# A change to a kernel

A Trainium2 kernel in Tile for eight cores. Each change is traced through the code before it is run; then its result is given, and at the end why.

## The inputs

From the reference program:

~~~python
kernel_name = 'mk_adj_preln_d4_adj_r2_5a9217'
~~~

The reference program's inputs, by name, type and shape, before any split over the cores:

~~~text
x: bfloat16 [2048, 128]
adj: bfloat16 [2048, 2048]
L0_gnn_weight: bfloat16 [128, 128]
L0_gnn_att_weight: bfloat16 [4, 64]
L2_gnn_W: bfloat16 [3, 128, 128]
L3_gnn_W: bfloat16 [128, 128]
L3_gnn_a: bfloat16 [1, 256]
~~~

## The kernel

This version passes the check below.

~~~python
from concourse import mybir
import concourse.bass as bass
from concourse.masks import make_identity
BF = mybir.dt.bfloat16
F32 = mybir.dt.float32
OP = mybir.AluOpType
ACTF = mybir.ActivationFunctionType
AX = mybir.AxisListType
GROUPS = [list(range(8))]
H = 4
EPS = 1e-5
NW0, NW1, NW2A, NW2, NW3, NW4A, NW4, NW5A, NW5 = 6, 3, 3, 6, 9, 3, 6, 3, 8
DHELP = (1, 3, 5, 7)
def input_shard_spec():
    return {"x": (("core_a", "core_b", "hbm"), None)}
def kernel(tc, ins, outs):
    nc = tc.nc
    x, adj = ins["x"], ins["adj"]
    out = outs[0]
    nc.scalar.preload_act_table_set("natural_log_exp_and_others")
    PE, DVE, ACT = mybir.EngineType.PE, mybir.EngineType.DVE, mybir.EngineType.Activation
    with tc.sbuf_pool(name="sb", bufs=1) as sb, tc.sbuf_pool(name="wk", bufs=2) as wk, \
            tc.psum_pool(name="ps", bufs=1) as ps, tc.manual_schedule(engines={PE, DVE, ACT}):
        def psbig():
            return ps.tile([128, 2, 512], F32, name="pbig", tag="big", bufs=2)
        def psmm(shape, dt=F32):
            return ps.tile(shape, dt, name="pmm", tag="mm", bufs=2)
        def behind(ld, trig):
            tc.add_manual_dep(ld.ins, trig.ins.name, mybir.DependencyInfo(mybir.DependencyClass.Sync, mybir.DependencyReason.DATA),
                              reason="load behind the send")
        xb = sb.tile([128, 2, 128], BF, name="xb")
        nc.sync.dma_start(out=xb[:], in_=x[:, :].rearrange("(p t) f -> p t f", t=2))
        wext = sb.tile([128, 136], BF, name="wext")
        nc.scalar.dma_start(out=wext[:, 0:128], in_=ins["L0_gnn_weight"][:, :])
        attb = sb.tile([128, 4, 2, 32], BF, name="attb")
        nc.scalar.dma_start(out=attb[:].rearrange("p h s o -> p (h s o)"),
                            in_=ins["L0_gnn_att_weight"][:, :].rearrange("(u h) o -> u (h o)", u=1).to_broadcast([128, 256]))
        pid = nc.sync.partition_id()
        arow = sb.tile([128, 2, 2048], BF, name="arow")
        arv = adj[bass.ds(pid * 256, 256), :].rearrange("(p t) j -> p t j", t=2)
        for q in range(4):
            nc.sync.dma_start(out=arow[:, :, q * 512:(q + 1) * 512], in_=arv[:, :, q * 512:(q + 1) * 512])
        epst = sb.tile([128, 2], F32, name="epst")
        nc.vector.memset(epst[:, 0:1], EPS)
        nc.vector.memset(epst[:, 1:2], 1e-30)
        ones = sb.tile([128, 128], BF, name="ones")
        nc.vector.memset(ones[:], 1.0)
        ident = sb.tile([128, 128], BF, name="ident")
        make_identity(nc, ident[:])
        identf = sb.tile([128, 128], F32, name="identf")
        make_identity(nc, identf[:])
        def ln_a(src, t, st, mv):
            nc.vector.bn_stats(out=st[:, t], in_=src[:, t])
            nc.vector.bn_aggr(out=mv[:, t], in_=st[:, t])
        def ln_tiles(src, dst, ts):
            st = wk.tile([128, 2, 6], F32, name="st")
            mv = wk.tile([128, 2, 2], F32, name="mv")
            ls = wk.tile([128, 2], F32, name="ls")
            rs = wk.tile([128, 2], F32, name="rs")
            xc = wk.tile([128, 2, 128], F32, name="xc")
            lo, hi = ts[0], ts[-1] + 1
            for t in ts:
                nc.vector.bn_stats(out=st[:, t], in_=src[:, t])
            for t in ts:
                nc.vector.bn_aggr(out=mv[:, t], in_=st[:, t])
            nc.scalar.activation(ls[:, lo:hi], mv[:, lo:hi, 1], ACTF.Ln, bias=epst[:, 0:1])
            nc.scalar.activation(rs[:, lo:hi], ls[:, lo:hi], ACTF.Exp, scale=-0.5)
            for t in ts:
                nc.vector.tensor_scalar(out=xc[:, t], in0=src[:, t], scalar1=mv[:, t, 0:1], scalar2=0.0,
                                        op0=OP.subtract, op1=OP.max)
            for t in ts:
                nc.vector.tensor_scalar_mul(dst[:, t], xc[:, t], rs[:, t:t + 1])
        def allgather(every, mine):
            m = mine if len(mine.shape) == 2 else mine.rearrange("p a b -> p (a b)")
            with tc.collective(replica_groups=GROUPS, shared_outs=[every], sems=1) as cc:
                (recv,) = cc.sems
                inc = cc.remote_dma_broadcast_einops(every, m, remote_sem=recv, repeat="R p f -> S p R f")
                cc.wait_inc(recv, inc, acquire=[every])
                return cc.last_trigger
        def transpose2(src, dst):
            pt = psmm([128, 2, 128], BF)
            for t in range(2):
                nc.tensor.transpose(pt[:, t], src[:, t], ident[:])
            nc.vector.tensor_copy(dst[:], pt[:])
        def warm(n):
            pw_ = psbig()
            for _ in range(n):
                nc.tensor.matmul(pw_[:, 0], ident[:], at[:, 0].rearrange("p a b -> p (a b)"), start=True, stop=True,
                                 skip_group_check=True)
        h0 = sb.tile([128, 2, 128], BF, name="h0")
        ln_tiles(xb, h0, (0, 1))
        wa = sb.tile([128, 2, 4], F32, name="wa")
        tmp = wk.tile([128, 2, 4, 32], F32, name="watmp", bufs=1)
        nc.vector.tensor_tensor(out=tmp[:], in0=wext[:, 0:128].rearrange("p (h o) -> p h o", h=4).unsqueeze(1).to_broadcast([128, 2, 4, 32]),
                                in1=attb[:].rearrange("p h s o -> p s h o"), op=OP.mult)
        nc.vector.tensor_reduce(out=wa[:], in_=tmp[:], axis=AX.X, op=OP.add)
        nc.vector.tensor_copy(wext[:, 128:136], wa[:].rearrange("p s h -> p (s h)"))
        warep = sb.tile([128, 4, 128], BF, name="warep")
        nc.gpsimd.tensor_copy(warep[:], wa[:, 0].unsqueeze(2).to_broadcast([128, 4, 128]))
        paya = sb.tile([128, 10], F32, name="paya")
        h0T = sb.tile([128, 2, 128], BF, name="h0T")
        pt0 = psmm([128, 2, 128], BF)
        for t in range(2):
            nc.tensor.transpose(pt0[:, t], h0[:, t], ident[:])
        nc.scalar.activation(h0T[:], pt0[:], ACTF.Copy, accum_out=paya[:, 9:10])
        pwh = psmm([128, 2, 136])
        for t in range(2):
            nc.tensor.matmul(pwh[:, t], h0T[:, t], wext[:], start=(t == 0), stop=(t == 1), skip_group_check=True)
        nc.vector.tensor_copy(paya[:, 0:8].rearrange("p (t h) -> p t h", t=2), pwh[:, :, 132:136])
        nc.vector.tensor_reduce(out=paya[:, 8:9], in_=pwh[:, :, 128:136], axis=AX.XY, op=OP.max, apply_absolute_value=True)
        eva = sb.tile([128, 8, 10], F32, name="eva")
        allgather(eva[:], paya[:])
        pc = sb.tile([128, 2, 8], F32, name="pc")
        nc.vector.tensor_copy(pc[:], pwh[:, :, 128:136])
        payb = sb.tile([128, 396], BF, name="payb")
        payD = payb[:, 0:264].rearrange("p (t h o) -> p t h o", t=2, h=4)
        payC = payb[:, 264:396].rearrange("p (h o) -> p h o", h=4)
        ec = sb.tile([128, 3, 4], F32, name="ec")
        nc.scalar.activation(ec[:, 0:2], pc[:, :, 4:8], ACTF.Exp, scale=0.2)
        nc.scalar.activation(ec[:, 2], pc[:, 1, 4:8], ACTF.Exp)
        nc.scalar.copy(payD[:, :, :, 32], ec[:, 0:2])
        nc.scalar.copy(payC[:, :, 32], ec[:, 2])
        whv = pwh[:, :, 0:128].rearrange("p t (h o) -> p t h o", h=4)
        nc.vector.tensor_tensor(out=payD[:, :, :, 0:32], in0=whv, in1=ec[:, 0:2].unsqueeze(3).to_broadcast([128, 2, 4, 32]), op=OP.mult)
        nc.vector.tensor_tensor(out=payC[:, :, 0:32], in0=whv[:, 1], in1=ec[:, 2].unsqueeze(2).to_broadcast([128, 4, 32]), op=OP.mult)
        evb = sb.tile([128, 8, 396], BF, name="evb")
        trigb = allgather(evb[:], payb[:])
        rrow = sb.tile([128, 4, 256], BF, name="rrow")
        for hp in range(2):
            prr = psmm([128, 2, 256])
            for hh in range(2):
                nc.tensor.matmul(prr[:, hh], warep[:, hp * 2 + hh], h0T[:].rearrange("p t f -> p (t f)"),
                                 start=(hh == 0), stop=(hh == 1), skip_group_check=True)
            nc.scalar.activation(rrow[:, hp * 2:hp * 2 + 2], prr[:], ACTF.Exp, scale=0.8)
        at = sb.tile([128, 8, 2, 256], BF, name="at")
        mt = sb.tile([128, 8, 2, 256], BF, name="mt")
        mrow = sb.tile([128, 2, 2048], BF, name="mrow")
        diag = sb.tile([128, 2, 4, 128], BF, name="diag")
        for r in range(8):
            pt = psmm([128, 2, 256], BF)
            for tj in range(2):
                for t in range(2):
                    nc.tensor.transpose(pt[:, tj, t * 128:(t + 1) * 128],
                                        arow[:, t, r * 256 + tj:(r + 1) * 256:2], ident[:])
            if r % 2:
                nc.scalar.copy(at[:, r], pt[:])
            else:
                nc.vector.tensor_copy(at[:, r], pt[:])
            if r % 2 == 0:
                q = r // 2
                nc.vector.tensor_scalar(out=mrow[:, :, q * 512:(q + 1) * 512], in0=arow[:, :, q * 512:(q + 1) * 512],
                                        scalar1=0.0, scalar2=None, op0=OP.is_gt)
            if r in (2, 4):
                t = r // 2 - 1
                nc.vector.tensor_tensor(out=diag[:, t], in0=rrow[:, :, t * 128:(t + 1) * 128],
                                        in1=ident[:].unsqueeze(1).to_broadcast([128, 4, 128]), op=OP.mult)
            if r % 2:
                nc.vector.tensor_scalar(out=mt[:, r - 1:r + 1], in0=at[:, r - 1:r + 1], scalar1=0.0, scalar2=None, op0=OP.is_gt)
        gg = sb.tile([128, 8, 4], F32, name="gg")
        gn = sb.tile([128, 8, 4], F32, name="gn")
        nc.scalar.activation(gg[:], eva[:, :, 0:4], ACTF.Exp, scale=0.8)
        nc.scalar.activation(gn[:], eva[:, :, 4:8], ACTF.Exp, scale=-0.8)
        nc.vector.tensor_scalar(out=gn[:], in0=gn[:], scalar1=-1.0, scalar2=None, op0=OP.mult)
        pat = [ps.tile([128, 4, 96], F32, name=f"pat{t}", tag=f"acc{t}") for t in range(2)]
        pbs, ems, eas = {}, {}, {}
        def dg(R):
            pbs[R] = psbig()
            for t in range(2):
                nc.tensor.matmul(pbs[R][:, t], mrow[:, t, R * 256 + 1:(R + 1) * 256:2], diag[:, t].rearrange("p h i -> p (h i)"),
                                 start=True, stop=True, skip_group_check=True)
        def relu(R):
            ea = wk.tile([128, 4, 2, 128], BF, name="ea", bufs=3)
            eas[R] = ea
            for h in range(4):
                src = pbs[R][:, :, h * 128:(h + 1) * 128]
                if h == 3 and R in DHELP:
                    nc.vector.tensor_scalar(out=ea[:, h], in0=src, scalar1=gn[:, R, h:h + 1], scalar2=0.0, op0=OP.add, op1=OP.max)
                else:
                    nc.scalar.activation(ea[:, h], src, ACTF.Relu, bias=gn[:, R, h:h + 1])
        def vmask(R):
            ev = wk.tile([128, 4, 256], BF, name="ev", bufs=3)
            for h in range(4):
                nc.vector.tensor_scalar(out=ev[:, h], in0=rrow[:, h], scalar1=gg[:, R, h:h + 1], scalar2=1.0,
                                        op0=OP.mult, op1=OP.max)
            em = wk.tile([128, 4, 256], BF, name="em", bufs=3)
            ems[R] = em
            eng = nc.gpsimd if R % 2 == 0 else nc.vector
            eng.tensor_tensor(out=em[:], in0=ev[:], in1=mt[:, R, 0].unsqueeze(1).to_broadcast([128, 4, 256]), op=OP.mult)
        first = [True, True]
        def attD(R, last=False):
            for t in range(2):
                sl = slice(t * 128, (t + 1) * 128)
                for h in range(4):
                    nc.tensor.matmul(pat[t][:, h], ems[R][:, h, sl], evb[:, R, h * 33:h * 33 + 96],
                                     start=first[t] and h == 0, stop=last and h == 3, skip_group_check=True)
                first[t] = False
        def mpay(R):
            for t in range(2):
                sl = slice(t * 128, (t + 1) * 128)
                nc.tensor.matmul(pat[t][:, :, 0:33], mt[:, R, 1, sl], evb[:, R, 132:264].rearrange("p (h o) -> p h o", h=4),
                                 start=False, stop=False, skip_group_check=True)
        def attC(R):
            for t in range(2):
                for h in range(4):
                    o = 264 + h * 33 if h < 2 else 300
                    w = 264 + h * 33 - o
                    nc.tensor.matmul(pat[t][:, h] if w == 0 else pat[t][:, h, 0:33], eas[R][:, h, t],
                                     evb[:, R, o:o + 96] if w == 0 else evb[:, R, 264 + h * 33:264 + (h + 1) * 33],
                                     start=False, stop=False, skip_group_check=True)
        dg(0)
        dg(1)
        flg = sb.tile([128, 1], F32, name="flg")
        nc.vector.tensor_reduce(out=flg[:], in_=eva[:, :, 8], axis=AX.X, op=OP.max)
        vmask(0)
        vmask(1)
        for R in range(8):
            relu(R)
            if R + 2 < 8:
                vmask(R + 2)
            if R % 2 == 0:
                attD(R + 1)
                mpay(R)
                attC(R)
                if R + 2 < 8:
                    dg(R + 2)
            else:
                mpay(R)
                attC(R)
                if R + 2 < 8:
                    dg(R + 2)
                attD(R - 1, last=(R == 7))
        hs = sb.tile([128, 1], F32, name="hs")
        nc.vector.tensor_reduce(out=hs[:], in_=eva[:, :, 9], axis=AX.X, op=OP.add)
        hsr = sb.tile([128, 128], BF, name="hsr")
        nc.vector.tensor_scalar(out=hsr[:], in0=hs[:].to_broadcast([128, 128]), scalar1=1.0 / 2048.0, scalar2=None, op0=OP.mult)
        pmean = psmm([128, 128])
        nc.tensor.matmul(pmean[:], hsr[:], wext[:, 0:128], start=True, stop=True)
        warm(NW0)
        acol = sb.tile([128, 8, 2, 256], BF, name="acol")
        acv = adj[:, bass.ds(pid * 256, 256)].rearrange("(r p t) i -> p r t i", r=8, t=2)
        for r in range(8):
            behind(nc.sync.dma_start(out=acol[:, r], in_=acv[:, r]), trigb)
        w2 = sb.tile([128, 3, 128], BF, name="w2")
        behind(nc.sync.dma_start(out=w2[:], in_=ins["L2_gnn_W"][:, :, :].rearrange("k o c -> o k c")), trigb)
        w3 = sb.tile([128, 128], BF, name="w3")
        behind(nc.sync.dma_start(out=w3[:], in_=ins["L3_gnn_W"][:, :]), trigb)
        a3 = sb.tile([128, 2, 128], BF, name="a3")
        behind(nc.sync.dma_start(out=a3[:].rearrange("p s o -> p (s o)"), in_=ins["L3_gnn_a"][:, :].to_broadcast([128, 256])), trigb)
        x1 = sb.tile([128, 2, 128], F32, name="x1")
        h1 = sb.tile([128, 2, 128], BF, name="h1")
        emp = sb.tile([128, 2, 4], F32, name="emp")
        den = sb.tile([128, 2, 4], F32, name="den")
        att = sb.tile([128, 2, 4, 32], F32, name="att")
        me = sb.tile([128, 2, 128], F32, name="me")
        for t in range(2):
            nc.vector.tensor_scalar(out=emp[:, t], in0=pat[t][:, :, 32], scalar1=0.0, scalar2=None, op0=OP.is_equal)
            nc.vector.tensor_tensor(out=den[:, t], in0=pat[t][:, :, 32], in1=emp[:, t], op=OP.add)
        for t in range(2):
            nc.scalar.mul(me[:, t], pmean[:], emp[:, t, 0:1])
        nc.vector.reciprocal(den[:], den[:])
        for t in range(2):
            nc.vector.tensor_tensor(out=att[:, t], in0=pat[t][:, :, 0:32], in1=den[:, t].unsqueeze(2).to_broadcast([128, 4, 32]), op=OP.mult)
        nc.vector.tensor_add(x1[:], xb[:], att[:].rearrange("p t h o -> p t (h o)"))
        nc.vector.tensor_add(x1[:], x1[:], me[:])
        ln_tiles(x1, h1, (0, 1))
        ev1 = sb.tile([128, 8, 256], BF, name="ev1")
        allgather(ev1[:], h1[:])
        pdeg = psmm([128, 2, 96])
        for t in range(2):
            for c in range(16):
                nc.tensor.matmul(pdeg[:, t], acol[:, c // 2, c % 2, t::2], ones[:, 0:96],
                                 start=(t == 0 and c == 0), stop=(c == 15), skip_group_check=True)
        idg = sb.tile([128, 2], F32, name="idg")
        dz = sb.tile([128, 2], F32, name="dz")
        nc.vector.tensor_scalar(out=dz[:], in0=pdeg[:, :, 0], scalar1=0.0, scalar2=None, op0=OP.is_equal)
        nc.vector.tensor_add(idg[:], pdeg[:, :, 0], dz[:])
        nc.vector.reciprocal(idg[:], idg[:])
        nc.vector.tensor_scalar(out=dz[:], in0=dz[:], scalar1=-1.0, scalar2=1.0, op0=OP.mult, op1=OP.add)
        nc.vector.tensor_mul(idg[:], idg[:], dz[:])
        w2T = sb.tile([128, 3, 128], BF, name="w2T")
        pw = psmm([128, 3, 128], BF)
        for k in range(3):
            nc.tensor.transpose(pw[:, k], w2[:, k], ident[:])
        w2f = sb.tile([128, 3, 128], F32, name="w2f")
        nc.vector.tensor_copy(w2f[:], pw[:])
        nc.vector.tensor_sub(w2T[:, 0], w2f[:, 0], w2f[:, 2])
        nc.vector.tensor_copy(w2T[:, 1], w2f[:, 1])
        nc.vector.tensor_scalar_mul(w2T[:, 2], w2f[:, 2], 2.0)
        warm(NW1)
        x2 = sb.tile([128, 2, 128], F32, name="x2")
        h2 = sb.tile([128, 2, 128], BF, name="h2")
        for t in range(2):
            p1 = psmm([128, 128])
            for c in range(16):
                nc.tensor.matmul(p1[:], acol[:, c // 2, c % 2, t::2], ev1[:, c // 2, (c % 2) * 128:(c % 2 + 1) * 128],
                                 start=(c == 0), stop=(c == 15))
            nc.vector.scalar_tensor_tensor(out=x2[:, t], in0=p1[:], scalar=idg[:, t:t + 1], in1=x1[:, t],
                                           op0=OP.mult, op1=OP.add)
            ln_tiles(x2, h2, (t,))
        ev2 = sb.tile([128, 8, 256], BF, name="ev2")
        allgather(ev2[:], h2[:])
        h2T = sb.tile([128, 2, 128], BF, name="h2T")
        warm(NW2A)
        transpose2(h2, h2T)
        warm(NW2)
        w3a = sb.tile([128, 2], F32, name="w3a")
        tmp3 = wk.tile([128, 2, 128], F32, name="tmp3", bufs=1)
        nc.vector.tensor_tensor(out=tmp3[:], in0=w3[:].unsqueeze(1).to_broadcast([128, 2, 128]), in1=a3[:], op=OP.mult)
        nc.vector.tensor_reduce(out=w3a[:], in_=tmp3[:], axis=AX.X, op=OP.add)
        w3e = sb.tile([128, 130], BF, name="w3e")
        nc.vector.tensor_copy(w3e[:, 0:128], w3[:])
        nc.vector.tensor_copy(w3e[:, 128:130], w3a[:])
        w3r = sb.tile([128, 2, 128], BF, name="w3r")
        nc.vector.tensor_copy(w3r[:], w3a[:].unsqueeze(2).to_broadcast([128, 2, 128]))
        pT = psmm([128, 256])
        for c in range(16):
            nc.tensor.matmul(pT[:], ev2[:, c // 2, (c % 2) * 128:(c % 2 + 1) * 128], at[:, c // 2, c % 2],
                             start=(c == 0), stop=(c == 15))
        t1T = sb.tile([128, 2, 128], BF, name="t1T")
        nc.vector.tensor_copy(t1T[:, 0], pT[:, 0:128])
        nc.scalar.copy(t1T[:, 1], pT[:, 128:256])
        pV = psmm([128, 2, 128])
        for t in range(2):
            nc.tensor.matmul(pV[:, t], t1T[:, t], w2T[:, 2], start=(t == 0), stop=(t == 1), skip_group_check=True)
        v = sb.tile([128, 2, 128], BF, name="v")
        nc.vector.tensor_copy(v[:, 0], pV[:, 0])
        nc.scalar.copy(v[:, 1], pV[:, 1])
        ev3 = sb.tile([128, 8, 256], BF, name="ev3")
        allgather(ev3[:], v[:])
        x3 = sb.tile([128, 2, 128], F32, name="x3")
        h3 = sb.tile([128, 2, 128], BF, name="h3")
        p2 = [psmm([128, 128]) for t in range(2)]
        for t in range(2):
            nc.tensor.matmul(p2[t][:], h2T[:, t], w2T[:, 0], start=True, stop=False)
            nc.tensor.matmul(p2[t][:], t1T[:, t], w2T[:, 1], start=False, stop=False)
        warm(NW3)
        for t in range(2):
            for c in range(16):
                nc.tensor.matmul(p2[t][:], at[:, c // 2, c % 2, t * 128:(t + 1) * 128],
                                 ev3[:, c // 2, (c % 2) * 128:(c % 2 + 1) * 128], start=False, stop=(c == 15))
            nc.vector.tensor_add(x3[:, t], p2[t][:], x2[:, t])
            ln_tiles(x3, h3, (t,))
        warm(NW4A)
        h3T = sb.tile([128, 2, 128], BF, name="h3T")
        transpose2(h3, h3T)
        pay4 = sb.tile([128, 134], F32, name="pay4")
        h3Tf = h3T[:].rearrange("p t f -> p (t f)")
        prc = ps.tile([128, 2, 256], F32, name="prc", tag="acc0")
        for s in range(2):
            nc.tensor.matmul(prc[:, s], w3r[:, s], h3Tf, start=(s == 0), stop=(s == 1), skip_group_check=True)
        pxw = psmm([128, 2, 130])
        for t in range(2):
            nc.tensor.matmul(pxw[:, t], h3T[:, t], w3e[:], start=(t == 0), stop=(t == 1), skip_group_check=True)
        nc.scalar.activation(pay4[:, 0:128].bitcast(BF), prc[:, 0], ACTF.Exp, scale=0.99)
        sc4 = pay4[:, 128:134].rearrange("p (s t) -> p s t", s=3)
        nc.scalar.activation(sc4[:, 0], pxw[:, :, 129], ACTF.Exp)
        nc.scalar.activation(sc4[:, 1], pxw[:, :, 129], ACTF.Exp, scale=0.01)
        nc.scalar.activation(sc4[:, 2], pxw[:, :, 128], ACTF.Exp, scale=0.99)
        ev4 = sb.tile([128, 8, 134], F32, name="ev4")
        allgather(ev4[:], pay4[:])
        xw = sb.tile([128, 2, 128], BF, name="xw")
        nc.vector.tensor_copy(xw[:], pxw[:, :, 0:128])
        evx = sb.tile([128, 8, 256], BF, name="evx")
        allgather(evx[:], xw[:])
        qr3 = sb.tile([128, 256], BF, name="qr3")
        nc.scalar.activation(qr3[:], prc[:, 1], ACTF.Exp, scale=0.99)
        warm(NW4)
        def sc(R, k, t):
            return ev4[:, R, 128 + k * 2 + t:129 + k * 2 + t]
        DTAGS = {0: "arow", 1: "mrow", 2: "mt", 3: "acol", 4: "evb"}
        den3 = []
        g1 = [psbig() for _ in range(2)]
        brow = ev4[:].bitcast(BF)[:, :, 0:256]
        for c in range(16):
            if c % 2 == 0:
                dpair = sb.tile([128, 2, 8, 256], BF, name=f"den3_{c}", tag=DTAGS.get(c // 2, f"den3_{c}"))
            d = dpair[:, c % 2]
            den3.append(d)
            nc.vector.tensor_scalar(out=d, in0=brow, scalar1=sc(c // 2, 0, c % 2), scalar2=sc(c // 2, 1, c % 2),
                                    op0=OP.mult, op1=OP.max)
            for j in range(8):
                nc.tensor.matmul(g1[j // 4][:, (j % 4) // 2, (j % 2) * 256:(j % 2 + 1) * 256],
                                 d[:, j // 2, (j % 2) * 128:(j % 2 + 1) * 128], at[:, c // 2, c % 2],
                                 start=(c == 0 and j % 2 == 0), stop=(c == 15), skip_group_check=True)
        pY = ps.tile([128, 2, 128], F32, name="pY", tag="acc1")
        a3ts = {}
        def finish(R, pn, js):
            lo, n = js[0] * 256, len(js) * 256
            sl = slice(lo, lo + n)
            if R not in a3ts:
                a3ts[R] = wk.tile([128, 512], BF, name="a3t")
            sq = wk.tile([128, 512], F32, name="sq")
            nc.scalar.activation(sq[:, sl], pn, ACTF.Square)
            nc.scalar.activation(sq[:, sl], sq[:, sl], ACTF.Ln, bias=epst[:, 1:2])
            rc = wk.tile([128, 512], BF, name="rc")
            nc.scalar.activation(rc[:, sl], sq[:, sl], ACTF.Exp, scale=-1.0)
            dT = wk.tile([128, 2, 256], BF, name="dT")
            for tj in js:
                nc.vector.tensor_scalar(out=dT[:, tj], in0=qr3[:], scalar1=sc(R, 2, tj), scalar2=1.0, op0=OP.mult, op1=OP.max)
            dn = wk.tile([128, 512], BF, name="dn")
            nc.vector.tensor_tensor(out=dn[:, sl], in0=pn, in1=dT[:].rearrange("p a b -> p (a b)")[:, sl], op=OP.mult)
            nc.vector.tensor_tensor(out=a3ts[R][:, sl], in0=dn[:, sl], in1=rc[:, sl], op=OP.mult)
        def ymm(R, js):
            for tj in js:
                for t in range(2):
                    nc.tensor.matmul(pY[:, t], a3ts[R][:, tj * 256 + t * 128:tj * 256 + (t + 1) * 128],
                                     evx[:, R, tj * 128:(tj + 1) * 128],
                                     start=(R == 0 and tj == 0 and t == 0), stop=(R == 7 and tj == 1), skip_group_check=True)
        pns = {}
        for R in range(4, 8):
            pn = psmm([128, 2, 256])
            pns[R] = pn
            for tj in range(2):
                for c in range(16):
                    nc.tensor.matmul(pn[:, tj], den3[c][:, R, tj * 128:(tj + 1) * 128], at[:, c // 2, c % 2],
                                     start=(c == 0 and tj == 0), stop=(c == 15), skip_group_check=True)
                if R == 4 and tj == 0:
                    finish(0, g1[0][:, 0], (0, 1))
                if R == 4 and tj == 1:
                    finish(1, g1[0][:, 1], (0, 1))
                    ymm(0, (0, 1))
                if R == 5 and tj == 0:
                    finish(2, g1[1][:, 0], (0, 1))
                    ymm(1, (0, 1))
                if R == 5 and tj == 1:
                    finish(3, g1[1][:, 1], (0, 1))
                    ymm(2, (0, 1))
                if R == 6 and tj == 0:
                    finish(4, pns[4][:].rearrange("p a b -> p (a b)"), (0, 1))
                    ymm(3, (0, 1))
                if R == 6 and tj == 1:
                    finish(5, pns[5][:].rearrange("p a b -> p (a b)"), (0, 1))
                    ymm(4, (0, 1))
                if R == 7 and tj == 0:
                    finish(6, pns[6][:].rearrange("p a b -> p (a b)"), (0, 1))
                    finish(7, pn[:, 0], (0,))
                    ymm(5, (0, 1))
        ymm(6, (0, 1))
        finish(7, pn[:, 1], (1,))
        ymm(7, (0,))
        warm(NW5A)
        ymm(7, (1,))
        y = sb.tile([128, 2, 128], BF, name="y")
        nc.vector.tensor_scalar_mul(y[:, 0], pY[:, 0], sc4[:, 1, 0:1])
        nc.scalar.mul(y[:, 1], pY[:, 1], sc4[:, 1, 1:2])
        ev5 = sb.tile([128, 8, 256], BF, name="ev5")
        allgather(ev5[:], y[:])
        warm(NW5)
        xo = sb.tile([128, 2, 128], BF, name="xo")
        for t in range(2):
            p3 = psmm([128, 128])
            for c in range(16):
                nc.tensor.matmul(p3[:], at[:, c // 2, c % 2, t * 128:(t + 1) * 128],
                                 ev5[:, c // 2, (c % 2) * 128:(c % 2 + 1) * 128], start=(c == 0), stop=(c == 15))
            nc.vector.tensor_add(xo[:, t], p3[:], x3[:, t])
        ev6 = sb.tile([128, 8, 256], BF, name="ev6")
        allgather(ev6[:], xo[:])
        ov = out[:, :].rearrange("(r p t) f -> p r (t f)", r=8, t=2)
        nc.sync.dma_start(out=ov[:, 0:4], in_=ev6[:, 0:4])
        nc.scalar.dma_start(out=ov[:, 4:8], in_=ev6[:, 4:8])
~~~

## The check

Each version is built for the chip and then run in the instruction-level simulator with its race detector on. The run must end, and the outputs must be finite and agree with the reference within bounds. A version can fail by a data race, a semaphore race, a deadlock, NaN or inf, wrong values, a read of memory that it has not written, or a refusal by the build. The simulator fills memory that was never written with NaN and refuses most reads of bytes that still belong to an earlier tile. Tile gives a tile its slot at its first write; tiles of one tag take their slots in the order in which the code first writes them, while other ready work may be reordered; a deadlock over slots is found when the kernel is built. The race detector takes semaphore waits and drains, with what follows from them, as order. Queue order serves between TensorE's matmuls and transposes, except in the row-tile case below; on another engine it does not order a compute instruction's write after an earlier compute instruction's read, whatever the distance. It also counts as data races, when nothing orders them, two engines on one PSUM bank and 32-partition quadrant, reads included; two matmuls from different row tiles of one tiling mode into one bank and quadrant; and two Pool instructions in which different Q7 cores both read or both write the same 16 partitions, the cores being counted from each operand's start partition. A wait on an engine's compute instruction covers its earlier compute instructions. Most reads of SBUF or PSUM bytes last written under another tensor's name are refused, padding included.

## Change 1, to the kernel above

~~~diff
--- before.py
+++ after.py
@@ -11,13 +11,14 @@
 EPS = 1e-5
 NW0, NW1, NW2A, NW2, NW3, NW4A, NW4, NW5A, NW5 = 6, 3, 3, 6, 9, 3, 6, 3, 8
 DHELP = (1, 3, 5, 7)
+POOLR = (0, 2, 4, 6)
+LIM = 40.0
 def input_shard_spec():
     return {"x": (("core_a", "core_b", "hbm"), None)}
 def kernel(tc, ins, outs):
     nc = tc.nc
     x, adj = ins["x"], ins["adj"]
     out = outs[0]
-    nc.scalar.preload_act_table_set("natural_log_exp_and_others")
     PE, DVE, ACT = mybir.EngineType.PE, mybir.EngineType.DVE, mybir.EngineType.Activation
     with tc.sbuf_pool(name="sb", bufs=1) as sb, tc.sbuf_pool(name="wk", bufs=2) as wk, \
             tc.psum_pool(name="ps", bufs=1) as ps, tc.manual_schedule(engines={PE, DVE, ACT}):
@@ -35,16 +36,21 @@
         attb = sb.tile([128, 4, 2, 32], BF, name="attb")
         nc.scalar.dma_start(out=attb[:].rearrange("p h s o -> p (h s o)"),
                             in_=ins["L0_gnn_att_weight"][:, :].rearrange("(u h) o -> u (h o)", u=1).to_broadcast([128, 256]))
+        nc.scalar.preload_act_table_set("natural_log_exp_and_others")
         pid = nc.sync.partition_id()
         arow = sb.tile([128, 2, 2048], BF, name="arow")
         arv = adj[bass.ds(pid * 256, 256), :].rearrange("(p t) j -> p t j", t=2)
-        for q in range(4):
-            nc.sync.dma_start(out=arow[:, :, q * 512:(q + 1) * 512], in_=arv[:, :, q * 512:(q + 1) * 512])
+        for q in range(2):
+            for t in range(2):
+                nc.sync.dma_start(out=arow[:, t, q * 1024:(q + 1) * 1024], in_=arv[:, t, q * 1024:(q + 1) * 1024])
         epst = sb.tile([128, 2], F32, name="epst")
         nc.vector.memset(epst[:, 0:1], EPS)
         nc.vector.memset(epst[:, 1:2], 1e-30)
         ones = sb.tile([128, 128], BF, name="ones")
         nc.vector.memset(ones[:], 1.0)
+        evbf = sb.tile([128, 8 * 396 + 64], BF, name="evb")
+        nc.vector.memset(evbf[:, 8 * 396:], 0.0)
+        evb = evbf[:, 0:8 * 396].rearrange("p (r f) -> p r f", r=8)
         ident = sb.tile([128, 128], BF, name="ident")
         make_identity(nc, ident[:])
         identf = sb.tile([128, 128], F32, name="identf")
@@ -82,22 +88,42 @@
             for t in range(2):
                 nc.tensor.transpose(pt[:, t], src[:, t], ident[:])
             nc.vector.tensor_copy(dst[:], pt[:])
-        def warm(n):
+        def warm(n, src=None):
             pw_ = psbig()
             for _ in range(n):
-                nc.tensor.matmul(pw_[:, 0], ident[:], at[:, 0].rearrange("p a b -> p (a b)"), start=True, stop=True,
+                nc.tensor.matmul(pw_[:, 0], ident[:], at[:, 0].rearrange("p a b -> p (a b)") if src is None else src, start=True, stop=True,
                                  skip_group_check=True)
+        def after(a, b):
+            tc.add_manual_dep(a.ins, b.ins.name, mybir.DependencyInfo(mybir.DependencyClass.NoSync, mybir.DependencyReason.SCHED_ONLY),
+                              reason="queue order")
         h0 = sb.tile([128, 2, 128], BF, name="h0")
-        ln_tiles(xb, h0, (0, 1))
         wa = sb.tile([128, 2, 4], F32, name="wa")
         tmp = wk.tile([128, 2, 4, 32], F32, name="watmp", bufs=1)
-        nc.vector.tensor_tensor(out=tmp[:], in0=wext[:, 0:128].rearrange("p (h o) -> p h o", h=4).unsqueeze(1).to_broadcast([128, 2, 4, 32]),
+        nc.gpsimd.tensor_tensor(out=tmp[:], in0=wext[:, 0:128].rearrange("p (h o) -> p h o", h=4).unsqueeze(1).to_broadcast([128, 2, 4, 32]),
                                 in1=attb[:].rearrange("p h s o -> p s h o"), op=OP.mult)
+        st = wk.tile([128, 2, 6], F32, name="st")
+        mv = wk.tile([128, 2, 2], F32, name="mv")
+        ls = wk.tile([128, 2], F32, name="ls")
+        rs = wk.tile([128, 2], F32, name="rs")
+        xc = wk.tile([128, 2, 128], F32, name="xc")
+        for t in range(2):
+            nc.vector.bn_stats(out=st[:, t], in_=xb[:, t])
+        for t in range(2):
+            nc.vector.bn_aggr(out=mv[:, t], in_=st[:, t])
+        nc.scalar.activation(ls[:], mv[:, :, 1], ACTF.Ln, bias=epst[:, 0:1])
+        nc.scalar.activation(rs[:], ls[:], ACTF.Exp, scale=-0.5)
+        for t in range(2):
+            nc.vector.tensor_scalar(out=xc[:, t], in0=xb[:, t], scalar1=mv[:, t, 0:1], scalar2=0.0, op0=OP.subtract, op1=OP.max)
         nc.vector.tensor_reduce(out=wa[:], in_=tmp[:], axis=AX.X, op=OP.add)
+        for t in range(2):
+            nc.vector.tensor_scalar_mul(h0[:, t], xc[:, t], rs[:, t:t + 1])
         nc.vector.tensor_copy(wext[:, 128:136], wa[:].rearrange("p s h -> p (s h)"))
-        warep = sb.tile([128, 4, 128], BF, name="warep")
-        nc.gpsimd.tensor_copy(warep[:], wa[:, 0].unsqueeze(2).to_broadcast([128, 4, 128]))
-        paya = sb.tile([128, 10], F32, name="paya")
+        mrow = sb.tile([128, 2, 2048], BF, name="mrow")
+        mdeg = sb.tile([128, 2, 2], F32, name="mdeg")
+        def mask_rows(q, t):
+            nc.vector.tensor_scalar(out=mrow[:, t, q * 1024:(q + 1) * 1024], in0=arow[:, t, q * 1024:(q + 1) * 1024],
+                                    scalar1=0.0, scalar2=0.0, op0=OP.is_gt, op1=OP.add, accum_out=mdeg[:, t, q:q + 1])
+        paya = sb.tile([128, 18], F32, name="paya")
         h0T = sb.tile([128, 2, 128], BF, name="h0T")
         pt0 = psmm([128, 2, 128], BF)
         for t in range(2):
@@ -106,63 +132,64 @@
         pwh = psmm([128, 2, 136])
         for t in range(2):
             nc.tensor.matmul(pwh[:, t], h0T[:, t], wext[:], start=(t == 0), stop=(t == 1), skip_group_check=True)
+        mask_rows(0, 0)
+        pcl = sb.tile([128, 2, 8], F32, name="pcl")
+        nc.vector.tensor_scalar(out=pcl[:], in0=pwh[:, :, 128:136], scalar1=LIM, scalar2=-LIM, op0=OP.min, op1=OP.max)
+        nc.vector.tensor_copy(paya[:, 10:18].rearrange("p (t h) -> p t h", t=2), pcl[:, :, 4:8])
         nc.vector.tensor_copy(paya[:, 0:8].rearrange("p (t h) -> p t h", t=2), pwh[:, :, 132:136])
         nc.vector.tensor_reduce(out=paya[:, 8:9], in_=pwh[:, :, 128:136], axis=AX.XY, op=OP.max, apply_absolute_value=True)
-        eva = sb.tile([128, 8, 10], F32, name="eva")
+        eva = sb.tile([128, 8, 18], F32, name="eva")
         allgather(eva[:], paya[:])
-        pc = sb.tile([128, 2, 8], F32, name="pc")
-        nc.vector.tensor_copy(pc[:], pwh[:, :, 128:136])
         payb = sb.tile([128, 396], BF, name="payb")
         payD = payb[:, 0:264].rearrange("p (t h o) -> p t h o", t=2, h=4)
         payC = payb[:, 264:396].rearrange("p (h o) -> p h o", h=4)
         ec = sb.tile([128, 3, 4], F32, name="ec")
-        nc.scalar.activation(ec[:, 0:2], pc[:, :, 4:8], ACTF.Exp, scale=0.2)
-        nc.scalar.activation(ec[:, 2], pc[:, 1, 4:8], ACTF.Exp)
+        rf = sb.tile([128, 2, 4], F32, name="rf")
+        nc.scalar.activation(ec[:, 0:2], pcl[:, :, 4:8], ACTF.Exp, scale=0.2)
+        nc.scalar.activation(ec[:, 2], pcl[:, 1, 4:8], ACTF.Exp)
+        nc.scalar.activation(rf[:], pcl[:, :, 0:4], ACTF.Exp, scale=0.8)
         nc.scalar.copy(payD[:, :, :, 32], ec[:, 0:2])
         nc.scalar.copy(payC[:, :, 32], ec[:, 2])
         whv = pwh[:, :, 0:128].rearrange("p t (h o) -> p t h o", h=4)
+        praw = sb.tile([128, 2, 4], F32, name="praw")
+        nc.vector.tensor_copy(praw[:], pwh[:, :, 128:132])
         nc.vector.tensor_tensor(out=payD[:, :, :, 0:32], in0=whv, in1=ec[:, 0:2].unsqueeze(3).to_broadcast([128, 2, 4, 32]), op=OP.mult)
         nc.vector.tensor_tensor(out=payC[:, :, 0:32], in0=whv[:, 1], in1=ec[:, 2].unsqueeze(2).to_broadcast([128, 4, 32]), op=OP.mult)
-        evb = sb.tile([128, 8, 396], BF, name="evb")
-        trigb = allgather(evb[:], payb[:])
+        trigb = allgather(evb, payb[:])
+        payw = sb.tile([128, 2, 128], BF, name="payw")
+        nc.scalar.copy(payw[:], pwh[:, :, 0:128])
+        diag = sb.tile([128, 2, 4, 128], BF, name="diag")
         rrow = sb.tile([128, 4, 256], BF, name="rrow")
-        for hp in range(2):
-            prr = psmm([128, 2, 256])
-            for hh in range(2):
-                nc.tensor.matmul(prr[:, hh], warep[:, hp * 2 + hh], h0T[:].rearrange("p t f -> p (t f)"),
-                                 start=(hh == 0), stop=(hh == 1), skip_group_check=True)
-            nc.scalar.activation(rrow[:, hp * 2:hp * 2 + 2], prr[:], ACTF.Exp, scale=0.8)
-        at = sb.tile([128, 8, 2, 256], BF, name="at")
+        for t in range(2):
+            for h in range(4):
+                if t == 0:
+                    nc.vector.tensor_scalar_mul(diag[:, t, h], ident[:], rf[:, t, h:h + 1])
+                else:
+                    nc.scalar.mul(diag[:, t, h], ident[:], rf[:, t, h:h + 1])
+        mask_rows(0, 1)
+        for t in range(2):
+            prr = ps.tile([128, 4, 128], F32, name="prr", tag=f"acc{t}")
+            nc.tensor.matmul(prr[:].rearrange("p h i -> p (h i)"), ones[:], diag[:, t].rearrange("p h i -> p (h i)"), start=True, stop=True)
+            nc.scalar.copy(rrow[:, :, t * 128:(t + 1) * 128], prr[:])
         mt = sb.tile([128, 8, 2, 256], BF, name="mt")
-        mrow = sb.tile([128, 2, 2048], BF, name="mrow")
-        diag = sb.tile([128, 2, 4, 128], BF, name="diag")
-        for r in range(8):
-            pt = psmm([128, 2, 256], BF)
-            for tj in range(2):
-                for t in range(2):
-                    nc.tensor.transpose(pt[:, tj, t * 128:(t + 1) * 128],
-                                        arow[:, t, r * 256 + tj:(r + 1) * 256:2], ident[:])
-            if r % 2:
-                nc.scalar.copy(at[:, r], pt[:])
+        def mask_cols(q, act):
+            pt = psmm([128, 2, 2, 256], BF)
+            for rr in range(2):
+                for tj in range(2):
+                    for t in range(2):
+                        nc.tensor.transpose(pt[:, rr, tj, t * 128:(t + 1) * 128],
+                                            mrow[:, t, (2 * q + rr) * 256 + tj:(2 * q + rr + 1) * 256:2], ident[:])
+            if act:
+                nc.scalar.copy(mt[:, 2 * q:2 * q + 2], pt[:])
             else:
-                nc.vector.tensor_copy(at[:, r], pt[:])
-            if r % 2 == 0:
-                q = r // 2
-                nc.vector.tensor_scalar(out=mrow[:, :, q * 512:(q + 1) * 512], in0=arow[:, :, q * 512:(q + 1) * 512],
-                                        scalar1=0.0, scalar2=None, op0=OP.is_gt)
-            if r in (2, 4):
-                t = r // 2 - 1
-                nc.vector.tensor_tensor(out=diag[:, t], in0=rrow[:, :, t * 128:(t + 1) * 128],
-                                        in1=ident[:].unsqueeze(1).to_broadcast([128, 4, 128]), op=OP.mult)
-            if r % 2:
-                nc.vector.tensor_scalar(out=mt[:, r - 1:r + 1], in0=at[:, r - 1:r + 1], scalar1=0.0, scalar2=None, op0=OP.is_gt)
+                nc.vector.tensor_copy(mt[:, 2 * q:2 * q + 2], pt[:])
         gg = sb.tile([128, 8, 4], F32, name="gg")
         gn = sb.tile([128, 8, 4], F32, name="gn")
-        nc.scalar.activation(gg[:], eva[:, :, 0:4], ACTF.Exp, scale=0.8)
-        nc.scalar.activation(gn[:], eva[:, :, 4:8], ACTF.Exp, scale=-0.8)
+        nc.scalar.activation(gg[:], eva[:, :, 10:14], ACTF.Exp, scale=0.8)
+        nc.scalar.activation(gn[:], eva[:, :, 14:18], ACTF.Exp, scale=-0.8)
         nc.vector.tensor_scalar(out=gn[:], in0=gn[:], scalar1=-1.0, scalar2=None, op0=OP.mult)
         pat = [ps.tile([128, 4, 96], F32, name=f"pat{t}", tag=f"acc{t}") for t in range(2)]
-        pbs, ems, eas = {}, {}, {}
+        pbs, ems, eas, emi = {}, {}, {}, {}
         def dg(R):
             pbs[R] = psbig()
             for t in range(2):
@@ -184,58 +211,89 @@
                                         op0=OP.mult, op1=OP.max)
             em = wk.tile([128, 4, 256], BF, name="em", bufs=3)
             ems[R] = em
-            eng = nc.gpsimd if R % 2 == 0 else nc.vector
-            eng.tensor_tensor(out=em[:], in0=ev[:], in1=mt[:, R, 0].unsqueeze(1).to_broadcast([128, 4, 256]), op=OP.mult)
+            eng = nc.gpsimd if R in POOLR else nc.vector
+            emi[R] = eng.tensor_tensor(out=em[:], in0=ev[:], in1=mt[:, R, 0].unsqueeze(1).to_broadcast([128, 4, 256]), op=OP.mult)
+            if R in POOLR:
+                after(emi[R], trigb)
         first = [True, True]
-        def attD(R, last=False):
+        def attD(R, t, last=False):
+            sl = slice(t * 128, (t + 1) * 128)
+            for h in range(4):
+                nc.tensor.matmul(pat[t][:, h], ems[R][:, h, sl], evb[:, R, h * 33:h * 33 + 96],
+                                 start=first[t] and h == 0, stop=last and h == 3, skip_group_check=True)
+            first[t] = False
+        def mpay(R, t):
+            sl = slice(t * 128, (t + 1) * 128)
+            nc.tensor.matmul(pat[t][:, :, 0:33], mt[:, R, 1, sl], evb[:, R, 132:264].rearrange("p (h o) -> p h o", h=4),
+                             start=False, stop=False, skip_group_check=True)
+        def attC(R, t, last=False):
+            for h in range(4):
+                o = R * 396 + 264 + h * 33
+                nc.tensor.matmul(pat[t][:, h], eas[R][:, h, t], evbf[:, o:o + 96],
+                                 start=False, stop=last and h == 3, skip_group_check=True)
+        def ordD(R):
             for t in range(2):
-                sl = slice(t * 128, (t + 1) * 128)
-                for h in range(4):
-                    nc.tensor.matmul(pat[t][:, h], ems[R][:, h, sl], evb[:, R, h * 33:h * 33 + 96],
-                                     start=first[t] and h == 0, stop=last and h == 3, skip_group_check=True)
-                first[t] = False
-        def mpay(R):
+                attD(R, t)
+        def ordC(R):
             for t in range(2):
-                sl = slice(t * 128, (t + 1) * 128)
-                nc.tensor.matmul(pat[t][:, :, 0:33], mt[:, R, 1, sl], evb[:, R, 132:264].rearrange("p (h o) -> p h o", h=4),
-                                 start=False, stop=False, skip_group_check=True)
-        def attC(R):
-            for t in range(2):
-                for h in range(4):
-                    o = 264 + h * 33 if h < 2 else 300
-                    w = 264 + h * 33 - o
-                    nc.tensor.matmul(pat[t][:, h] if w == 0 else pat[t][:, h, 0:33], eas[R][:, h, t],
-                                     evb[:, R, o:o + 96] if w == 0 else evb[:, R, 264 + h * 33:264 + (h + 1) * 33],
-                                     start=False, stop=False, skip_group_check=True)
+                mpay(R, t)
+                attC(R, t)
+        mask_cols(0, False)
         dg(0)
         dg(1)
+        vmask(0)
+        mask_rows(1, 0)
+        vmask(1)
+        mask_rows(1, 1)
+        mask_cols(1, False)
+        vmask(2)
+        emp = sb.tile([128, 2], F32, name="emp")
+        hs = sb.tile([128, 1], F32, name="hs")
+        hsr = sb.tile([128, 128], BF, name="hsr")
+        meanb = sb.tile([128, 4, 33], BF, name="meanb")
+        dge = sb.tile([128, 2, 128], BF, name="dge")
         flg = sb.tile([128, 1], F32, name="flg")
-        nc.vector.tensor_reduce(out=flg[:], in_=eva[:, :, 8], axis=AX.X, op=OP.max)
-        vmask(0)
-        vmask(1)
+        evw = sb.tile([128, 8, 256], BF, name="evw")
+        DPOS = {0: (), 1: (1,), 2: (0,), 3: (3,), 4: (2,), 5: (5,), 6: (4,), 7: (7, 6)}
         for R in range(8):
             relu(R)
+            if R + 3 < 8 and R != 0:
+                vmask(R + 2)
+            elif R in (5, ):
+                vmask(R + 2)
+            if R in (0, 2):
+                mask_cols(2 + R // 2, False)
+            for r in DPOS[R]:
+                if R < 7:
+                    ordD(r)
+            if R < 7:
+                ordC(R)
             if R + 2 < 8:
-                vmask(R + 2)
-            if R % 2 == 0:
-                attD(R + 1)
-                mpay(R)
-                attC(R)
-                if R + 2 < 8:
-                    dg(R + 2)
-            else:
-                mpay(R)
-                attC(R)
-                if R + 2 < 8:
-                    dg(R + 2)
-                attD(R - 1, last=(R == 7))
-        hs = sb.tile([128, 1], F32, name="hs")
-        nc.vector.tensor_reduce(out=hs[:], in_=eva[:, :, 9], axis=AX.X, op=OP.add)
-        hsr = sb.tile([128, 128], BF, name="hsr")
-        nc.vector.tensor_scalar(out=hsr[:], in0=hs[:].to_broadcast([128, 128]), scalar1=1.0 / 2048.0, scalar2=None, op0=OP.mult)
-        pmean = psmm([128, 128])
-        nc.tensor.matmul(pmean[:], hsr[:], wext[:, 0:128], start=True, stop=True)
-        warm(NW0)
+                dg(R + 2)
+            if R == 2:
+                nc.vector.tensor_tensor(out=emp[:], in0=mdeg[:, :, 0], in1=mdeg[:, :, 1], op=OP.add)
+                nc.vector.tensor_scalar(out=emp[:], in0=emp[:], scalar1=0.0, scalar2=None, op0=OP.is_equal)
+                nc.vector.tensor_reduce(out=hs[:], in_=eva[:, :, 9], axis=AX.X, op=OP.add)
+                nc.vector.tensor_scalar(out=hsr[:], in0=hs[:].to_broadcast([128, 128]), scalar1=1.0 / 2048.0, scalar2=None, op0=OP.mult)
+                for t in range(2):
+                    nc.vector.tensor_scalar_mul(dge[:, t], ident[:], emp[:, t:t + 1])
+                nc.vector.memset(meanb[:, :, 32], 1.0)
+                nc.vector.tensor_reduce(out=flg[:], in_=eva[:, :, 8], axis=AX.X, op=OP.max)
+                pmean = psmm([128, 128])
+                nc.tensor.matmul(pmean[:], hsr[:], wext[:, 0:128], start=True, stop=True)
+                nc.vector.tensor_copy(meanb[:, :, 0:32], pmean[:].rearrange("p (h o) -> p h o", h=4))
+            if R == 4:
+                for t in range(2):
+                    nc.tensor.matmul(pat[t][:, :, 0:33], dge[:, t], meanb[:], start=False, stop=False, skip_group_check=True)
+        for t in range(2):
+            for r in DPOS[7]:
+                attD(r, t)
+            mpay(7, t)
+            attC(7, t, True)
+        warm(NW0, mrow[:, 0, 0:512])
+        trigw = allgather(evw[:], payw[:])
+        after(trigw, emi[2])
+        after(emi[4], trigw)
         acol = sb.tile([128, 8, 2, 256], BF, name="acol")
         acv = adj[:, bass.ds(pid * 256, 256)].rearrange("(r p t) i -> p r t i", r=8, t=2)
         for r in range(8):
@@ -248,23 +306,30 @@
         behind(nc.sync.dma_start(out=a3[:].rearrange("p s o -> p (s o)"), in_=ins["L3_gnn_a"][:, :].to_broadcast([128, 256])), trigb)
         x1 = sb.tile([128, 2, 128], F32, name="x1")
         h1 = sb.tile([128, 2, 128], BF, name="h1")
-        emp = sb.tile([128, 2, 4], F32, name="emp")
         den = sb.tile([128, 2, 4], F32, name="den")
         att = sb.tile([128, 2, 4, 32], F32, name="att")
-        me = sb.tile([128, 2, 128], F32, name="me")
-        for t in range(2):
-            nc.vector.tensor_scalar(out=emp[:, t], in0=pat[t][:, :, 32], scalar1=0.0, scalar2=None, op0=OP.is_equal)
-            nc.vector.tensor_tensor(out=den[:, t], in0=pat[t][:, :, 32], in1=emp[:, t], op=OP.add)
-        for t in range(2):
-            nc.scalar.mul(me[:, t], pmean[:], emp[:, t, 0:1])
-        nc.vector.reciprocal(den[:], den[:])
-        for t in range(2):
+        for t in range(2):
+            nc.vector.reciprocal(den[:, t], pat[t][:, :, 32])
             nc.vector.tensor_tensor(out=att[:, t], in0=pat[t][:, :, 0:32], in1=den[:, t].unsqueeze(2).to_broadcast([128, 4, 32]), op=OP.mult)
-        nc.vector.tensor_add(x1[:], xb[:], att[:].rearrange("p t h o -> p t (h o)"))
-        nc.vector.tensor_add(x1[:], x1[:], me[:])
-        ln_tiles(x1, h1, (0, 1))
+        for t in range(2):
+            nc.vector.tensor_add(x1[:, t], xb[:, t], att[:, t].rearrange("p h o -> p (h o)"))
+            ln_tiles(x1, h1, (t,))
+        at = sb.tile([128, 8, 2, 256], BF, name="at")
+        def adj_cols(q, act):
+            pt = psmm([128, 2, 2, 256], BF)
+            for rr in range(2):
+                for tj in range(2):
+                    for t in range(2):
+                        nc.tensor.transpose(pt[:, rr, tj, t * 128:(t + 1) * 128],
+                                            arow[:, t, (2 * q + rr) * 256 + tj:(2 * q + rr + 1) * 256:2], ident[:])
+            if act:
+                nc.scalar.copy(at[:, 2 * q:2 * q + 2], pt[:])
+            else:
+                nc.vector.tensor_copy(at[:, 2 * q:2 * q + 2], pt[:])
         ev1 = sb.tile([128, 8, 256], BF, name="ev1")
         allgather(ev1[:], h1[:])
+        adj_cols(0, True)
+        adj_cols(1, False)
         pdeg = psmm([128, 2, 96])
         for t in range(2):
             for c in range(16):
@@ -300,8 +365,9 @@
         ev2 = sb.tile([128, 8, 256], BF, name="ev2")
         allgather(ev2[:], h2[:])
         h2T = sb.tile([128, 2, 128], BF, name="h2T")
-        warm(NW2A)
         transpose2(h2, h2T)
+        adj_cols(2, True)
+        adj_cols(3, False)
         warm(NW2)
         w3a = sb.tile([128, 2], F32, name="w3a")
         tmp3 = wk.tile([128, 2, 128], F32, name="tmp3", bufs=1)
~~~

### Trace

1. Hunks in order.
- Constants POOLR and LIM are added, and the activation table preload moves.
- The arow loads become four, split by t and by 1024 columns.
- evbf is [128, 3232] BF under the name "evb", with a 64-column zero tail; evb becomes a view of it.
- warm takes a source, and after() adds a queue edge.
- h0's norm is written out inline, and tmp moves to Pool.
- mrow and mdeg come from mask_rows. warep goes. paya and eva grow to 18 columns.
- pcl (clamped), rf, praw, payw and diag are new. prr moves to tags acc0/acc1.
- mt now comes from transposes of mrow (mask_cols, tag mm).
- gg and gn read eva 10:18. emi edges are added on Pool.
- attD, mpay and attC take t. The loop order is set by DPOS. emp, meanb and dge move inside the loop.
- A new gather goes to evw, with two after() edges. The x1 code is per t.
- at is filled later by adj_cols, and warm(NW2A) goes.

2. Loads and masks. The (q,t) pairs are (0,0), (0,1), (1,0), (1,1), each `arow[:, t, q * 1024:(q + 1) * 1024]`, so all 2 x 2048 columns are written. mask_rows is called for the same four pairs, with mask_rows(0, 1) and (1, x) placed before the transposes that need them. mask_cols(0) reads columns 0 to 511. dg(0) and dg(1) read columns below 512. mask_cols(1) reads 512 to 1023, and mask_cols(2) reads 1024 to 1535. All four mdeg cells are written before the R == 2 sum.

3. evbf bounds. attC reads `o = R * 396 + 264 + h * 33` to o+96. At R=0, h=0 that is 264 to 360. At R=7, h=3 it is 2772+264+99 = 3135 to 3231, inside 3232. The last 63 of those columns fall in the zeroed tail, or for smaller R in the next rank's block, which the gather fills. Those land in columns 33 to 95 of a head, which `pat[t][:, :, 32]` and 0:32 never read. attD's h=3 reads 99 to 195 of the rank's own 396. Bounds hold.

4. PSUM space. big holds 2 x 2 banks. mm holds 2 banks, since [128,2,2,256] BF is 2048 bytes. acc0 and acc1 hold one each, which makes eight. prr is 4 x 128 x 4 = 2048 bytes, so it fills its acc bank. mm order is pt0, pwh, mask 0 and mask 1; the slot of mask 1 needs pwh's last reader, `nc.scalar.copy(payw[:], pwh[:, :, 0:128])`, which stands earlier on ACT.

5. Do the em slots deadlock? There are three bufs. vmask runs 0, 1, 2 before the loop, then 3, 4, 5, 6, 7 at R=1 to 5. The strictest reuse gives em3 the slot of em0, freed by attD(0) at R=2. PE before that needs relu(1), dg(3) and mask_cols(3); the first stands before vmask(3) on DVE, and the mm slots were emptied by DVE copies standing before it too. Under the same strictest reuse em5 would wait for attD(2) at R=4, and PE needs relu(3) and hsr first, both earlier on DVE; em7 would wait for attD(4) at R=6, which needs em4 from Pool. No cycle.

6. Do the Pool edges close a cycle? In after(a, b), a follows b, by the same argument order as behind(). So emi[0] and emi[2] follow trigb, trigw follows emi[2], and emi[4] follows trigw. trigw needs payw (ACT, early) and the fresh evw. Neither needs PE work that waits for em4. The printed lines show no ring, though emi[4] hangs on an instruction traced later.

7. Who opens the accumulation in pat? The only start flag is in attD: `start=first[t] and h == 0`. mpay and attC carry `start=False`. In the earlier code R=0 ran attD(1) before mpay(0). Now `DPOS = {0: (), 1: (1,), ...}`. By hand:
- R=0: relu(0), mask_cols(2), no ordD, then ordC(0), that is mpay(0,0), four attC(0,0), mpay(0,1), four attC(0,1), all with start=False.
- R=1: ordD(1), first[t] still True, so h=0 is issued with start=True.
- R=4: ordD(2) with start=False. R=7: attD(7), attD(6), mpay, attC.
So the first matmul into each pat tile lacks start.

8. What does mpay(0,t) meet in the bank? pat[t] has tag acc{t}, one buffer, and takes its slot at that first write. The previous tenant is prr, whose `nc.tensor.matmul(prr[:]..., start=True, stop=True)` wrote all 512 fp32 columns over 128 partitions. The Trainium skill's PSUM page states that a matmul sets the bits of the columns it writes, and that a later one without first_mm adds where the bit is set. ScalarE's copy out of prr changes no bit. So mpay(0,t), on columns 0 to 32 of each 96-column head, adds to bytes last written under the name prr. It needs the old content of another tile. The check refuses such a read.

9. If the add were let through, what follows? attD(1,t) at R=1 with start=True clears the bits of the whole bank, by the skill's PSUM page. h=0 overwrites columns 0 to 95, and h=1 to 3 find clear bits and overwrite 96 to 383. Every column of pat is replaced, so the stale prr data vanishes, but so does all of mpay(0) and attC(0). That is the odd-row half of rank 0: 128 of 2048 source rows are missing from numerator and denominator. The loss would show as wrong values, or as NaN or inf where a row loses every term. No later line restores it, since ordC(0) runs once.

10. Remaining places. meanb's column 32 and 0:32 are written before R=4, and dge too; `pmean` takes an mm slot already emptied. den now takes a reciprocal of pat directly; for an empty row the dge matmul adds 1. evw and praw have no reader. at is first written by adj_cols(0), before warm(NW1) and pT read it; adj_cols(2) and (3) precede pT. arow's bytes go to a dpair later, after adj_cols. warm(NW0) reads mrow, already written. tmp on Pool has only SBUF operands.

11. Weighing. The fault of steps 7 to 9 holds on every schedule, since PE keeps program order. It is met first at mpay(0,0), as an accumulate onto prr's leftover bytes, before the lost rank-0 terms could reach an output. The forecast is a refused read of another tile's data, with wrong values as the runner-up should the simulator not count the accumulate as a read.

Verdict before the run: it reads memory that it has not written, or goes out of bounds (chance of passing: 8 in 100).

### Result

The version read memory that it had not written, or went out of bounds.

~~~text
concourse.bass_interp.WorkerFailure: Worker process crashed during simulation: 1 (exit code 1), 2 (exit code 1), 3 (exit code 1), 4 (exit code 1), 5 (exit code 1), 6 (exit code 1)
Worker 1 raised RuntimeError: Attempt to read data for psum tensor pat0_221 (id: 5) accessed memory that's potentially conflicting with
- prr_209 (line 171, id: 3)
(The other workers' errors are in this exception's `raised`, and on stderr.)
~~~

## Trying a fix

Steps 7 and 8 found this fault. The message's `pat0_221` (id 5) is `pat[0]`, and `prr_209` (line 171, id 3) is the earlier tenant of tag `acc0`. The repair tried here puts the start flag on PE's first write to each `pat` tile.

~~~diff
--- before.py
+++ after.py
@@ -231,5 +231,6 @@
                 o = R * 396 + 264 + h * 33
                 nc.tensor.matmul(pat[t][:, h], eas[R][:, h, t], evbf[:, o:o + 96],
-                                 start=False, stop=last and h == 3, skip_group_check=True)
+                                 start=first[t] and h == 0, stop=last and h == 3, skip_group_check=True)
+            first[t] = False
         def ordD(R):
             for t in range(2):
@@ -237,6 +238,6 @@
         def ordC(R):
             for t in range(2):
+                attC(R, t)
                 mpay(R, t)
-                attC(R, t)
         mask_cols(0, False)
         dg(0)
~~~

attC(0, t) now opens each bank: h = 0 clears the bits, and four writes of 96 columns cover all 384 before mpay(0, t) adds to 33 per head. attD(1) then adds, so rank 0 is kept. No write mixes set and clear bits. PSUM stays at eight banks, and the swap adds no slot wait. A second fault hidden in the later gathers, Pool edges or values remains the main risk. Chance of passing: 77 in 100.

The patched version passed the check.

The run confirms that `attC(0, t)` can open each bank and that the later gathers and Pool edges pass; no chip ran the patched version. It cures the fault: rank 0's terms stay in the sum. The swap in `ordC` gives up issuing `mpay(R, t)` ahead of the `eas[R]` tiles for R below 7. `mpay` still carries no start flag, so a later reorder that puts it first would need one.

## Why change 1 failed

The rule that decides comes from the check and the Trainium skill's PSUM page together: a matmul without a start flag adds onto what the bank holds wherever the written bit is set, and the check refuses such a read of bytes last written under another tile's name.

Before the change, `attD(1)` ran ahead of `mpay(0)`, so a start came first, and `prr` lay in tag `mm`.

A chip would be harmed too (not run), by the loss that step 9 traces.

The trace in hindsight. The forecast before the run was right. Step 7 decided it by running `DPOS` by hand, and step 8 joined that to `prr` in the same `acc{t}` slot; both hold. Step 1 misreads part of the diff, without effect on the verdict: `diag` is not new but moved and built differently, and `meanb` and `dge` are new tiles, declared before the loop and only written inside it.

The result settles the doubt left in step 11: the simulator does count such an accumulating matmul as a read. The pass of the patched version agrees with steps 4 to 6, which found no slot or queue cycle. Step 9's loss of rank 0's odd rows is absent from the patched version, because `attD(1, t)` no longer starts a group there. Step 6 judged the Pool edges from the printed lines only.

To carry over. When a change reorders matmuls that share one PSUM accumulator, trace which one is issued first and check that it carries the start flag, unless the bank was zeroed beforehand, and that no later one of the same sum carries it. Check also which tile last wrote that tag's slot.
